# A change to a kernel

A Trainium2 kernel in raw Bass. Each change is traced through the code before it is run; then its result is given, and at the end why.

## The inputs

From the reference program:

~~~python
kernel_name = 'mk_flamingo_gated_d4_seqx_r4_c4c661'
~~~

The reference program's inputs, by name, type and shape:

~~~text
x: float32 [8, 112, 256]
ctx_1024: float32 [8, 375, 256]
fside_BxSxS2_0: float32 [8, 112, 375]
mask_BxSxS2_ik1: int32 [8, 112, 375]
g_xattn: float32 [4]
g_ffn: float32 [4]
L0_xattn_ln1_g: float32 [256]
L0_xattn_ln1_b: float32 [256]
L0_xattn_ln2_g: float32 [256]
L0_xattn_ln2_b: float32 [256]
L0_xattn_Wq: float32 [256, 1024]
L0_xattn_Wkv: float32 [256, 2048]
L0_xattn_Wo: float32 [1024, 256]
L0_ffn_U1: float32 [256, 64]
L0_ffn_V1: float32 [64, 1024]
L0_ffn_b1: float32 [1024]
L0_ffn_U2: float32 [1024, 64]
L0_ffn_V2: float32 [64, 256]
L0_ffn_b2: float32 [256]
L1_xattn_Wq: float32 [256, 256]
L1_xattn_Wkv: float32 [256, 512]
L1_ffn_W_r: float32 [256, 256]
L1_ffn_W_k: float32 [256, 256]
L1_ffn_W_v: float32 [256, 256]
L1_ffn_mu_r: float32 [256]
L1_ffn_mu_k: float32 [256]
L2_xattn_wq_k: float32 [256, 256]
L2_xattn_wq_b: float32 [256]
L2_xattn_wk_k: float32 [256, 256]
L2_xattn_wk_b: float32 [256]
L2_xattn_wv_k: float32 [256, 256]
L2_xattn_wv_b: float32 [256]
L2_xattn_wo_k: float32 [256, 256]
L2_xattn_wo_b: float32 [256]
L2_ffn_wg: float32 [8, 256]
L2_ffn_w1: float32 [8, 1024, 256]
L2_ffn_w3: float32 [8, 1024, 256]
L2_ffn_w2: float32 [8, 256, 1024]
L3_xattn_Wq: float32 [256, 256]
L3_xattn_bq: float32 [256]
L3_xattn_Wk: float32 [256, 256]
L3_xattn_bk: float32 [256]
L3_xattn_Wv: float32 [256, 256]
L3_xattn_bv: float32 [256]
L3_xattn_Wo: float32 [256, 256]
L3_xattn_bo: float32 [256]
L3_ffn_ln1_g: float32 [256]
L3_ffn_ln1_b: float32 [256]
L3_ffn_w1: float32 [1024, 256]
L3_ffn_b1: float32 [1024]
L3_ffn_ln2_g: float32 [1024]
L3_ffn_ln2_b: float32 [1024]
L3_ffn_w2: float32 [256, 1024]
L3_ffn_b2: float32 [256]
~~~

## The kernel

This version passes the check below. Parts that the changes do not touch are left out, as marked.

~~~python
from contextlib import ExitStack
import concourse.bass as bass
from concourse import mybir
ALU = mybir.AluOpType
ACT = mybir.ActivationFunctionType
AX = mybir.AxisListType.X
F32 = mybir.dt.float32
F32R = mybir.dt.float32r
BF16 = mybir.dt.bfloat16
I32 = mybir.dt.int32
P = 128
B = 8
T = 112
S2 = 375
D = 256
DC = D // P
R = B * T
# ... lines 18 to 27 left out
    def __init__(self, nc, ctx, st, phase, words=ARENA, side="left"):
        self.nc, self.ctx, self.phase, self.words = nc, ctx, phase, words
        self.arena = ctx.enter_context(nc.sbuf_tensor(f"{phase}_arena", [P, words], F32, side=side)) if words else None
        self.banks = st["banks"]
        self.at, self.bank = 0, 0
        self.used = st["semaphores"]
    def sb(self, name, shape, dt=F32):
        size = 1
# ... lines 36 to 50 left out
    def ps(self, name, banks=1):
        first = self.bank
        self.bank += banks
        assert self.bank <= 8
        return self.banks[:, first, :] if banks == 1 else self.banks[:, first:first + banks, :]
    def sem(self, name):
        self.used.append(self.nc.alloc_semaphore(name=f"{self.phase}_{name}"))
        return self.used[-1]
def recycle_semaphores(nc, st, most=90):
# ... lines 60 to 63 left out
def split_product(pe, out, stationary, moving, start, stop):
    (sh, sl), (mh, ml) = stationary, moving
    pe.matmul(out, sh, mh, start=start, stop=False)
    pe.matmul(out, sh, ml, start=False, stop=False)
    return pe.matmul(out, sl, mh, start=False, stop=stop)
def broadcast_rows(ap, rows):
    return bass.AP(tensor=ap.tensor, offset=ap.offset, ap=[[0, rows], *[list(d) for d in ap.ap]])
# ... lines 71 to 76 left out
    def __init__(self, m, st, twice=False):
        st["turn"], st["ahead"], st["powered"] = 1 - st["turn"], self.ROWS, self.ROWS
        self.x, self.half, self.twice = st["x"], st["half"], twice
        self.stats, self.mv, self.ve, self.rstd = st["norms"][st["turn"]]
        self.stats_done, self.mv_done, self.ve_done = m.sem("f_stats_done"), m.sem("f_mv_done"), m.sem("f_ve_done")
# ... lines 82 to 91 left out
    def gather(self, dve, b):
        dve.wait_ge(self.stats_done, b + 1)
        dve.bn_aggr(self.mv[:, b, :], self.stats[:, b, :]).then_inc(self.mv_done, 1)
    def power(self, pool):
        rows = slice(0, self.ROWS)
# ... lines 97 to 99 left out
    def __init__(self, m, st, out, banks, twice=False, affine=None, place=None):
        self.x, self.ident, self.out = st["x"], st["ident"], out
# ... lines 102 to 104 left out
        self.xn = place if place is not None else m.sb("n_xn", [T, B, D])
# ... lines 106 to 120 left out
        rest = slice(self.powered, B)
        pool.wait_ge(self.ve_done, 1)
        pool.tensor_tensor(self.rstd[:, rest], self.ve[:, rest], self.half[:, rest], ALU.pow).then_inc(self.rstd_done, 1)
    def vector_statistics(self, dve):
        for n, b in enumerate(range(self.ahead, B)):
            dve.bn_stats(self.stats[:, b, :], self.x[:, b, :]).then_inc(self.stats_done, 1)
        for n, b in enumerate(range(self.ahead, B)):
            dve.wait_ge(self.stats_done, n + 1)
            dve.bn_aggr(self.mv[:, b, :], self.stats[:, b, :]).then_inc(self.mv_done, 1)
        dve.wait_ge(self.mv_done, B - self.ahead)
        add_epsilon(dve, self.ve[:, self.ahead:B], self.mv[:, self.ahead:B, 1], self.twice).then_inc(self.ve_done, 1)
# ... lines 132 to 139 left out
    def vector_output(self, dve):
        self.vector_rows(dve)
        self.vector_turned(dve)
# ... lines 143 to 162 left out
def narrow_attention(nc, st, phase, io, wq, wk, wv, wo, qb, kb, vb, ob, group=None, mask=None, gate=0, next_twice=False, spare=None):
    x, ident, tg, banks = st["x"], st["ident"], st["tanh_g"], st["banks"]
# ... lines 165 to 187 left out
    ordered = first + [later[n] for n in sorted(later)]
    place = {p: j for j, p in enumerate(ordered)}
# ... lines 190 to 198 left out
        raw = [m.sb(f"raw{u}", [P, DC, S2]) for u in range(2)]
# ... lines 200 to 202 left out
        xs, qm = m.sb("xs", [P, DC, R]), m.sb("qm", [P, DC, 2, R])
# ... lines 204 to 210 left out
        total, inv = m.sb("total", [T, 2, H]), m.sb("inv", [T, 2, H])
# ... lines 212 to 222 left out
        raw_loaded = [m.sem(f"raw_loaded{u}") for u in range(2)]
# ... lines 224 to 227 left out
        w_high = {n: m.sem(f"w_{n}_high") for n in "kv"}
        w_low = {n: m.sem(f"w_{n}_low") for n in "kv"}
# ... lines 230 to 238 left out
        norm = Normalized(m, st, xs, [banks[:, j, :] for j in range(4)])
# ... lines 240 to 500 left out
            def low_weights(n):
                dve.wait_ge(w_high[n], 1)
                dve.tensor_tensor(w_parts[n][1][:], w_raw[n], w_parts[n][0][:].bitcast(F32),
                                  ALU.subtract).then_inc(w_low[n], 1)
# ... lines 505 to 644 left out
def wide_attention(nc, st, phase, xT, io, wq, wk, wv, wo, latent_gb, ctx_gb, gate=0):
    x, ident, tg, headmask, banks = st["x"], st["ident"], st["tanh_g"], st["headmask"], st["banks"]
# ... lines 647 to 649 left out
    INNER, MC, STEPS = wq.shape[1], 8, 8
    PAIRS = STEPS * B
    SCALE = 0.125
    AHEAD, KR, PR = 3, 4, 3
# ... lines 654 to 660 left out
        rest = [("V", g % STEPS, g // STEPS)] if g < PAIRS else []
# ... lines 662 to 670 left out
    ordered = first + [p for keys, rest in steps for p in keys + rest]
    place = {p: j for j, p in enumerate(ordered)}
# ... lines 673 to 679 left out
        xs = [m.rounded(f"x_{k}", [P, DC, R]) for k in ("high", "low")]
# ... lines 681 to 686 left out
        raw = m.sb("raw", [P, DC, S2])
        rows = [m.sb(f"rows{u}", [CR, 3, D]) for u in range(2)]
# ... lines 689 to 693 left out
        negmax, total, inv = (m.sb(n, [T, 4, 2]) for n in ("negmax", "total", "inv"))
# ... lines 695 to 700 left out
        w_high = {n: m.sem(f"w_{n}_high") for n in "kqv"}
        w_low = {n: m.sem(f"w_{n}_low") for n in "kqv"}
        rows_loaded = [m.sem(f"rows_loaded{u}") for u in range(2)]
        small_loaded, cleared, evened = m.sem("small_loaded"), m.sem("cleared"), m.sem("evened")
        x_loaded, g_loaded, tanh_made, ident_made = (m.sem(n) for n in ("x_loaded", "g_loaded", "tanh_made", "ident_made"))
        ctx_high, ctx_low, lat_copied, x_high, x_low = (m.sem(n) for n in (
            "ctx_high", "ctx_low", "lat_copied", "x_high", "x_low"))
# ... lines 708 to 714 left out
        norm = Normalized(m, st, xT, [banks[:, j, :] for j in range(4)], True, latent_gb,
                          late_place[0:T, 0:B * D].rearrange("t (b d) -> t b d", b=B))
# ... lines 717 to 855 left out
            def turn(n):
                for s in range(2):
                    pe.wait_ge(p_ready, 2 * n + s + 1)
                    if n:
                        pe.wait_ge(pt_copied, 2 * n - 1 + s)
                    for c in range(NC):
                        mm = pe.transpose(psT[s][0:SZ, c * T:(c + 1) * T], prob[n % PR][s][:, SZ * c:SZ * c + SZ],
                                          ident[0:T, 0:T])
                    mm.then_inc(t_ready, 1)
# ... lines 865 to 933 left out
            def low_weights(n):
                dve.wait_ge(w_high[n], 1)
                dve.tensor_tensor(w_parts[n][1][:], w_raw[n], w_parts[n][0][:].bitcast(F32),
                                  ALU.subtract).then_inc(w_low[n], 1)
# ... lines 938 to 1076 left out
def single_attention(nc, st, phase, io, wq, wk, wv, gate=1):
    x, ident, tg, banks = st["x"], st["ident"], st["tanh_g"], st["banks"]
    NC = 3
    SCALE = 1.0 / 16
    ctxT, ctx_rows = io["ctxT"], io["ctx"]
    with ExitStack() as ctx:
        m = Memory(nc, ctx, st, phase, words=ARENA)
        mix = m.sb("mix", [P, DC, D])
        xs, qs = (m.sb(n, [P, DC, R]) for n in ("xs", "qs"))
        wqs, wks, wvs, wqT, wkT = (m.sb(n, [P, DC, D]) for n in ("wq", "wk", "wv", "wqT", "wkT"))
        raw = [m.sb(f"raw{b}", [P, DC, S2]) for b in range(B)]
        rows = [m.sb(f"rows{b}", [CR, NC, D]) for b in range(B)]
# ... lines 1089 to 1091 left out
        negmax, total, inv, gain = (m.sb(n, [T, B]) for n in ("negmax", "total", "inv", "gain"))
        psS, psT, psU, psV = ([banks[:, 2 * n + u, :] for u in range(2)] for n in range(4))
        wq_loaded, wk_loaded, wv_loaded = (m.sem(n) for n in ("wq_loaded", "wk_loaded", "wv_loaded"))
        raw_loaded, rows_loaded = ([m.sem(f"{n}{b}") for b in range(B)] for n in ("raw_loaded", "rows_loaded"))
# ... lines 1096 to 1102 left out
        norm = Normalized(m, st, xs, [banks[:, j, :] for j in range(4)])
# ... lines 1104 to 1125 left out
        def _(pe):
# ... lines 1127 to 1144 left out
            def turn(b):
                pe.wait_ge(exp_done, b + 1)
                if b > 1:
                    pe.wait_ge(t_moved, b - 1)
                for c in range(NC):
                    mm = pe.transpose(psT[b % 2][0:CR, c * T:(c + 1) * T], prob[b % 2][:, CR * c:CR * c + CR],
                                      ident[0:T, 0:T])
                mm.then_inc(t_ready, 1)
# ... lines 1153 to 1281 left out
def low_rank_ffn(nc, st, xT, io, gate=4):
# ... lines 1283 to 1285 left out
    with ExitStack() as ctx:
# ... lines 1287 to 1301 left out
        y_ready, y_added = m.sem("y_ready"), m.sem("y_added")
        norm = Normalized(m, st, xT, psA)
# ... lines 1304 to 1321 left out
        def _(pe):
# ... lines 1323 to 1343 left out
            for b in range(B):
                pe.wait_ge(q_copied, b // (B // 2) + 1)
                after(pe, y_added, b - 3)
                pe.matmul(psA[b % 4][0:T, 0:D], qT[:, b * T:(b + 1) * T], v2[:],
                          start=True, stop=True).then_inc(y_ready, 1)
# ... lines 1349 to 1357 left out
        def _(dve):
# ... lines 1359 to 1368 left out
            for b in range(B):
                dve.wait_ge(y_ready, b + 1)
# ... lines 1371 to 1375 left out
def shift_ffn(nc, st, xT, io, gate=5):
    x, tg = st["x"], st["tanh_g"]
    with ExitStack() as ctx:
# ... lines 1379 to 1381 left out
        rest = m.sb("rest", [P, 2, DC])
# ... lines 1383 to 1394 left out
        norm = Normalized(m, st, xT, psA)
# ... lines 1396 to 1408 left out
        def _(dve):
# ... lines 1410 to 1413 left out
            dve.tensor_scalar(rest[:], mu[:], -1.0, 1.0, ALU.mult, ALU.add).then_inc(rest_made, 1)
# ... lines 1415 to 1465 left out
        def _(act):
# ... lines 1467 to 1469 left out
            for b in range(B):
                act.wait_ge(r_ready, b + 1)
# ... lines 1472 to 1480 stand in the diff
        def place(*shape):
            words = 1
            for n in shape:
                words *= n
            view = scratch[0:T, self.at:self.at + words]
            self.at += words
            names = "abcd"[:len(shape)]
            if len(shape) > 1:
                view = view.rearrange(f"t ({' '.join(names)}) -> t {' '.join(names)}", **dict(zip(names, shape)))
# ... lines 1490 to 1496 stand in the diff
        self.one = m.sb("r_one", [T, 2, B, E])
        self.rev, self.before = m.sb("r_rev", [T, B, E]), m.sb("r_before", [T, E, E])
        self.row_at, self.starts = m.sb("r_row_at", [T, size]), m.sb("r_starts", [T, blocks + 2])
# ... lines 1500 to 1503 left out
        self.top, self.itop, self.max, self.sum, self.inv = (m.sb(f"r_{n}", [T, B]) for n in (
            "top", "itop", "max", "sum", "inv"))
        self.best, self.first = m.sb("r_best", [T, 2, B]), m.sb("r_first", [T, 2, B])
# ... lines 1507 to 1513 stand in the diff
        self.lists = m.sb("r_lists", [T, 2 * B, 2, blocks], BF16)
        self.token_f = m.sb("r_token_f", [P, size // P, blocks])
        self.token = m.sb("r_token", [P, size // P, blocks], I32)
# ... lines 1517 to 1527 stand in the diff
    def gpsimd(self, pool):
        E, s = self.E, self.s_consts
# ... lines 1530 to 1555 left out
    def tensor_count(self, pe):
        E = self.E
# ... lines 1558 to 1566 left out
    def tensor_lists(self, pe):
        W = 2 * self.blocks
        for h in range(self.size // P):
            for n in range(2 * B):
                pe.wait_ge(self.s_hot_made, n + 1)
# ... lines 1572 to 1577 stand in the diff
        act.wait_ge(self.s_shifted_done, 1)
        act.activation(self.e, self.shifted, ACT.Exp, scale=CAP).then_inc(self.s_e_done, 1)
    def vector(self, dve):
        E, K, step = self.E, self.blocks, self.s_step
        count = [0]
        def stepped(op):
            op.then_inc(step, 1)
            count[0] += 1
        def settle():
            dve.wait_ge(step, count[0])
# ... lines 1588 to 1593 left out
        dve.tensor_tensor(self.shifted, self.capped, wide(self.max), ALU.subtract).then_inc(self.s_shifted_done, 1)
# ... lines 1595 to 1620 left out
        settle()
        dve.tensor_scalar(self.best, self.best, self.st["tanh_g"][0:T, self.gate:self.gate + 1], None, ALU.mult
# ... lines 1623 to 1630 stand in the diff
        stepped(dve.tensor_tensor(self.before_more, self.before, self.more.unsqueeze(1).to_broadcast([T, E, E]), ALU.mult))
        settle()
# ... lines 1633 to 1647 left out
        dve.tensor_copy(self.expert, self.expert_f).then_inc(self.s_expert_made, 1)
        dve.tensor_copy(self.slot_index, self.slot).then_inc(self.s_slot_made, 1)
# ... lines 1650 to 1658 left out
        stepped(dve.tensor_scalar(self.lists[:, :, 1, :], self.inside, self.t_at, None, ALU.mult))
        settle()
# ... lines 1661 to 1684 stand in the diff
        m = Memory(nc, ctx, st, "f2", words=ARENA - 12 * SLAB - 4 * DC * SIZE - 4 * IC * SIZE)
        up_w = [[m.rounded(f"up{u}_{k}", [P, 2, DC, I]) for k in ("high", "low")] for u in range(2)]
# ... lines 1687 to 1721 stand in the diff
                return [w[:].rearrange("p c d -> p (c d)") for w in down_w[k % 2]]
# ... lines 1723 to 1770 stand in the diff
            low_weights(pool, 0, 0, 4)
            low_weights(pool, 0, 1, 4)
            pool.wait_ge(x_stored, 16)
            pool.wait_ge(norm.turned, 2 * DC)
# ... lines 1775 to 1789 stand in the diff
                                            bass.IndirectOffsetOnAxis(routing.slot_index[:, B * k + b:B * k + b + 1], 0)
                                            ).then_inc(got_loaded[b], 16)
# ... lines 1792 to 1954 stand in the diff
                    if k:
                        dve.wait_ge(added, 2 * b + 1)
                    dve.scalar_tensor_tensor(x[:, b, :], got[:, k, b, :], routing.best[:, k, b:b + 1], x[:, b, :],
                                             ALU.mult, ALU.add).then_inc(added, 1)
# ... lines 1959 to 1967 stand in the diff
                if b + 2 < B:
                    gathered(b + 2)
                returned(b)
                if b:
                    dve.wait_ge(finished, b)
                    follow.row(dve, b - 1)
ROUND = 1.5 * 2.0 ** 23
class QuantizedWeights:
    QUARTERS = 4
    def __init__(self, nc, ctx, st, io):
        self.io = io
        self.HID = HID = io["L3_ffn_w1T"].shape[1]
        self.HC = HID // P
        SLAB = DC * HID
        self.slab = SLAB
        m = Memory(nc, ctx, dict(st, semaphores=[]), "qw", words=3 * SLAB + 3 * HID + 3 * D + P + 44, side="right")
# ... lines 1984 to 1988 left out
        self.total, self.mean, self.scale = (m.sb(n, [P, 2]) for n in ("total", "mean", "scale"))
# ... lines 1990 to 2001 left out
    def scalar(self, act, j):
# ... lines 2003 to 2005 left out
        part = slice(h * self.slab // 2, (h + 1) * self.slab // 2)
# ... lines 2007 to 2012 left out
    def vector(self, dve, ps, tg):
        dve.tensor_reduce(self.total, ps[:, 0:4].rearrange("p (k h) -> p k h", h=2), AX, ALU.add).then_inc(self.step, 1)
        dve.wait_ge(self.step, 1)
        dve.tensor_scalar(self.mean, self.total, 1.0 / (D * self.HID), 1e-5, ALU.mult, ALU.max).then_inc(self.step, 1)
        dve.wait_ge(self.step, 2)
        dve.reciprocal(self.scale, self.mean).then_inc(self.scaled, 1)
        dve.tensor_scalar(self.gained, self.mean[:, 1:2], tg, None, ALU.mult).then_inc(self.step, 1)
# ... lines 2020 to 2023 left out
    def gpsimd(self, pool, j):
        op, piece = j % 3, j // 3
        k, f = piece // self.QUARTERS, piece % self.QUARTERS
        part = slice(f * self.slab // self.QUARTERS, (f + 1) * self.slab // self.QUARTERS)
# ... lines 2028 to 2039 left out
    STEPS = 6 * QUARTERS
def quantized_ffn(nc, st, qw, out, gate=7):
    x, ident = st["x"], st["ident"]
    HID, HC = qw.HID, qw.HC
    q1 = qw.q[0].rearrange("p (c n) -> p c n", c=DC)
    q2 = qw.q[1].rearrange("p (c n) -> p c n", c=HC)
    with ExitStack() as ctx:
        m = Memory(nc, ctx, st, "f3", words=26000)
        norm = Normalized(m, st, None, [], twice=True)
# ... lines 2049 to 2056 left out
        total, negmean, spread, ve, rstd = (m.sb(n, [T, B]) for n in ("total", "negmean", "spread", "ve", "rstd"))
        psU = [m.ps(f"psU{j}", 2) for j in range(2)]
        psX = m.ps("psX")[:, 0:DC * T].rearrange("p (c t) -> p c t", t=T)
        psZ = m.ps("psZ", 2)[:, :, 0:HC // 2 * T].rearrange("p k (c t) -> p k c t", t=T)
        psY = m.ps("psY")
        h_step, h_ready, h_undone, h_whole, h_turned, h_moved, h_diag = (m.sem(n) for n in (
# ... lines 2063 to 2067 left out
        y_ready, y_added, stored = m.sem("y_ready"), m.sem("y_added"), m.sem("stored")
# ... lines 2069 to 2076 left out
        def _(pool):
            def diagonal(place, undo, b, undone, sem, busy):
# ... lines 2079 to 2081 left out
                pool.tensor_scalar(place[b % 2], ident[0:T, 0:T], undo[:, b:b + 1], None, ALU.mult).then_inc(sem, 1)
# ... lines 2083 to 2094 left out
        def _(pe):
            def turn_rows(b):
# ... lines 2097 to 2101 left out
                mm.then_inc(h_turned, 1)
# ... lines 2103 to 2109 left out
            def up(b):
                pe.wait_ge(h_moved, b + 1)
                for f in range(2):
                    for c in range(DC):
                        mm = pe.matmul(psU[b % 2][0:T, f, :], hT[b % 2][:, c, :], q1[:, c, 512 * f:512 * f + 512],
                                       start=False, stop=(c == DC - 1))
                mm.then_inc(u_ready, 1)
            def turn_hidden(b):
                pe.wait_ge(z_whole, b + 1)
                if b:
                    pe.wait_ge(z_moved, b)
                for c in range(HC):
                    mm = pe.transpose(psZ[:, c // (HC // 2), c % (HC // 2), :], z[b % 3][:, c * P:(c + 1) * P],
                                      ident[0:T, 0:T])
                mm.then_inc(z_turned, 1)
            def down(b):
                pe.wait_ge(z_diag, b + 1)
                if b:
                    pe.wait_ge(y_added, b)
                pe.matmul(psY[0:T, 0:D], diag2[b % 2], qw.b2, start=True, stop=False)
                pe.wait_ge(z_moved, b + 1)
                for c in range(HC):
                    mm = pe.matmul(psY[0:T, 0:D], zT[b % 2][:, c, :], q2[:, c, :],
                                   start=False, stop=(c == HC - 1))
                mm.then_inc(y_ready, 1)
# ... lines 2135 to 2151 left out
        def _(act):
# ... lines 2153 to 2161 left out
            def gelu(b):
                act.wait_ge(u_ready, b + 1)
                if b > 2:
                    act.wait_ge(z_turned, b - 2)
                act.activation(z[b % 3], psU[b % 2][0:T, :, :].rearrange("t f n -> t (f n)"), ACT.Gelu,
                               scale=back1[:, b:b + 1], accum_out=total[:, b:b + 1]).then_inc(gelu_done, 1)
# ... lines 2168 to 2204 left out
        def _(dve):
            def rows(b):
# ... lines 2207 to 2270 left out
def flamingo_program(nc, io, out, layers=range(8)):
    with ExitStack() as ctx:
        def sb(name, shape):
            return ctx.enter_context(nc.sbuf_tensor(name, shape, F32))
        st = dict(x=sb("x", [T, B, D]), ident=sb("ident", [P, P]), tanh_g=sb("tanh_g", [P, 8]),
                  headmask=sb("headmask", [P, 8]),
                  banks=ctx.enter_context(nc.psum_tensor("banks", [P, 8, 512], F32)),
# ... lines 2278 to 2280 left out
        xT = sb("xT", [P, DC, R])
# ... lines 2282 to 2317 left out
        elif name in swap:
# ... lines 2319 to 2322 left out
def kernel(**inputs):
# ... lines 2324 to 2329 left out
    io = {name: nc.dram_tensor(f"in_{name}", a.shape, _mybir.dt.from_np(a.dtype), kind="ExternalInput").ap()
# ... lines 2331 to 2335 left out
~~~

## The check

Each version is built for the chip and then run in the instruction-level simulator with its race detector on. The run must end, and the outputs must be finite and agree with the reference within bounds. A version can fail by a data race, a semaphore race, a deadlock, NaN or inf, wrong values, a read of memory that it has not written, or a refusal by the build. The simulator fills memory that was never written with NaN and refuses most reads of bytes that still belong to an earlier tile.

## Change 1, to the kernel above

~~~diff
--- before.py
+++ after.py
@@ -1472,9 +1472,10 @@
                 act.activation(r[:, b, :], psR[b % 4][0:T, 0:D], ACT.Sigmoid).then_inc(r_done, 1)
 CAP = 30.0
 class Assignment:
-    def __init__(self, m, st, xT, wgT, ps, size, blocks, gate=6):
+    def __init__(self, m, st, xT, wgT, ps, size, blocks, late, gate=6):
         self.wgT, self.xT, self.st, self.gate = wgT, xT, st, gate
-        self.size, self.blocks = size, blocks
+        self.size, self.blocks, self.late = size, blocks, late
+        self.spans = (R + size - 1) // size
         self.E = E = wgT.shape[1]
         scratch = xT[:].rearrange("p c r -> p (c r)")
         self.at = 0
@@ -1490,7 +1491,7 @@
             return view
         (self.capped, self.shifted, self.e, self.p, self.eq1, self.w1, self.p2, self.eq2, self.w2,
          self.base) = (place(B, E) for n in range(10))
-        self.over, self.before_more, self.picked = place(E, 3), place(E, E), place(2, B, E)
+        self.over, self.before_more, self.picked = place(E, self.spans - 1), place(E, E), place(2, B, E)
         self.reached, self.inside = place(2 * B, blocks + 1), place(2 * B, blocks)
         assert self.at <= scratch.shape[1]
         self.wg = m.sb("r_wg", [P, DC, E])
@@ -1507,7 +1508,9 @@
         self.more, self.start, self.last = (m.sb(f"r_{n}", [T, E]) for n in ("more", "start", "last"))
         self.slot, self.block_of, self.row = (m.sb(f"r_{n}", [T, 2 * B]) for n in ("slot", "block_of", "row"))
         self.row_b = m.sb("r_row_b", [T, size], BF16)
-        self.last_w, self.last_weight = m.sb("r_last_w", [T, 2, B]), m.sb("r_last_weight", [T, B])
+        self.part = [m.sb(f"r_part{j}", [T, 2 * B], BF16) for j in range(3)]
+        self.remain = [m.sb(f"r_remain{j}", [T, 2 * B]) for j in range(2)]
+        self.weights, self.slot_weight = m.sb("r_weights", [T, 2 * B, 3, late], BF16), m.sb("r_slot_weight", [P, late])
         self.slot_index = m.sb("r_slot_index", [T, 2 * B], I32)
         self.passed, self.expert_f = m.sb("r_passed", [1, blocks, E - 1]), m.sb("r_expert_f", [1, blocks])
         self.expert = m.sb("r_expert", [1, blocks], I32)
@@ -1517,11 +1520,14 @@
         self.psL = ps[0:T, 0:B * E].rearrange("p (b e) -> p b e", e=E)
         self.psC = ps[0:T, B * E:2 * B * E + E]
         self.psT = ps[:, 256:256 + size // P * 2 * blocks]
+        self.psW = ps[:, 384:384 + 3 * late]
         (self.s_loaded, self.s_consts, self.s_l_ready, self.s_capped_done, self.s_shifted_done, self.s_e_done,
          self.s_step, self.s_sel_made, self.s_counted, self.s_expert_made, self.s_hot_made, self.s_listed,
-         self.s_token_made, self.s_slot_made, self.s_weighted) = (m.sem(f"r_{n}") for n in (
+         self.s_token_made, self.s_slot_made, self.s_weighted, self.s_parts_made, self.s_weights_listed,
+         self.s_slot_weighted) = (m.sem(f"r_{n}") for n in (
              "loaded", "consts", "l_ready", "capped_done", "shifted_done", "e_done", "step", "sel_made", "counted",
-             "expert_made", "hot_made", "listed", "token_made", "slot_made", "weighted"))
+             "expert_made", "hot_made", "listed", "token_made", "slot_made", "weighted", "parts_made", "weights_listed",
+             "slot_weighted"))
         self.hot = None
     def sync(self, sp):
         sp.dma_start(self.wg[:], self.wgT.rearrange("(c p) e -> p c e", p=P)).then_inc(self.s_loaded, 16)
@@ -1572,6 +1578,12 @@
                 mm = pe.matmul(self.psT[:, h * W:(h + 1) * W], self.hot[:, n, P * h:P * h + P],
                                self.lists[:, n].rearrange("t s k -> t (s k)"), start=(n == 0), stop=(n == 2 * B - 1))
         mm.then_inc(self.s_listed, 1)
+    def tensor_weights(self, pe):
+        pe.wait_ge(self.s_parts_made, 3)
+        for n in range(2 * B):
+            mm = pe.matmul(self.psW, self.hot[:, n, 0:P], self.weights[:, n].rearrange("t j h -> t (j h)"),
+                           start=(n == 0), stop=(n == 2 * B - 1))
+        mm.then_inc(self.s_weights_listed, 1)
     def scalar(self, act):
         act.wait_ge(self.s_l_ready, 1)
         act.activation(self.capped, self.psL, ACT.Tanh, scale=1.0 / CAP).then_inc(self.s_capped_done, 1)
@@ -1623,8 +1635,8 @@
                           ).then_inc(self.s_weighted, 1)
         dve.wait_ge(self.s_counted, 1)
         total = self.psC[:, B * E:(B + 1) * E]
-        stepped(dve.tensor_tensor(self.over, total.unsqueeze(2).to_broadcast([T, E, 3]),
-                                  self.starts[:, 1:4].unsqueeze(1).to_broadcast([T, E, 3]), ALU.is_gt))
+        stepped(dve.tensor_tensor(self.over, total.unsqueeze(2).to_broadcast([T, E, self.spans - 1]),
+                                  self.starts[:, 1:self.spans].unsqueeze(1).to_broadcast([T, E, self.spans - 1]), ALU.is_gt))
         settle()
         stepped(dve.tensor_reduce(self.more, self.over, AX, ALU.add))
         settle()
@@ -1661,24 +1673,36 @@
         for n in range(2 * B):
             dve.tensor_scalar(self.hot[:, n, :], self.row_b, self.row[:, n:n + 1], None, ALU.is_equal
                               ).then_inc(self.s_hot_made, 1)
-        stepped(dve.tensor_tensor(self.last_w, self.inside[:, :, K - 1].rearrange("t (k b) -> t k b", k=2), self.best,
-                                  ALU.mult))
-        settle()
-        dve.tensor_tensor(self.last_weight, self.last_w[:, 0, :], self.last_w[:, 1, :], ALU.add
-                          ).then_inc(self.s_weighted, 1)
         dve.wait_ge(self.s_listed, 1)
         stepped(dve.tensor_reduce(self.token_f, self.psT.rearrange("p (h s k) -> p h k s", s=2, k=K), AX, ALU.add))
         settle()
         dve.tensor_scalar(self.token, self.token_f, -1.0, 0.0, ALU.add, ALU.max).then_inc(self.s_token_made, 1)
+        whole = self.best.rearrange("t k b -> t (k b)")
+        dve.wait_ge(self.s_weighted, 1)
+        for j in range(3):
+            stepped(dve.tensor_copy(self.part[j], whole))
+            settle()
+            if j < 2:
+                stepped(dve.tensor_tensor(self.remain[j], whole, self.part[j], ALU.subtract))
+                whole = self.remain[j]
+                settle()
+            dve.tensor_tensor(self.weights[:, :, j, :], self.inside[:, :, K - self.late:K],
+                              self.part[j].unsqueeze(2).to_broadcast([T, 2 * B, self.late]), ALU.mult
+                              ).then_inc(self.s_parts_made, 1)
+        dve.wait_ge(self.s_weights_listed, 1)
+        dve.tensor_reduce(self.slot_weight, self.psW.rearrange("p (j h) -> p h j", j=3), AX, ALU.add
+                          ).then_inc(self.s_slot_weighted, 1)
 def sparse_ffn(nc, st, xT, io):
     x, ident = st["x"], st["ident"]
     E, _, I = io["L2_ffn_w1T"].shape
     IC = I // P
-    SIZE = 256
-    HALVES = SIZE // P
+    SIZE = P
     BLOCKS = (2 * R + E * SIZE - 1) // SIZE
-    GROUPS = IC // 2
+    LATE = 2
+    HI = I // 2
+    QC = HI // P
     SLAB = DC * I
+    RING = 5
     rows_dram = nc.dram_tensor("f2_rows", (R, D), F32).ap()
     y_dram = nc.dram_tensor("f2_y", (BLOCKS * SIZE, D), F32).ap()
     with ExitStack() as ctx:
@@ -1687,35 +1711,35 @@
         down_w = [[m.rounded(f"down{u}_{k}", [P, IC, D]) for k in ("high", "low")] for u in range(2)]
         xs = [[m.rounded(f"x{u}_{k}", [P, DC, SIZE]) for k in ("high", "low")] for u in range(2)]
         hs = [[m.rounded(f"h{u}_{k}", [P, IC, SIZE]) for k in ("high", "low")] for u in range(2)]
-        raw_place = m.sb("raw", [P, 3 * SLAB])
-        raw = [raw_place[:, j * SLAB:(j + 1) * SLAB] for j in range(3)]
-        gel_place = m.sb("gel", [P, 4 * 2 * SIZE])
-        gel, gated = ([gel_place[:, (2 * n + j) * 2 * SIZE:(2 * n + j + 1) * 2 * SIZE] for j in range(2)] for n in range(2))
+        raw_place = m.sb("raw", [P, RING * SLAB])
+        raw = [raw_place[:, j * SLAB:(j + 1) * SLAB] for j in range(RING)]
+        gel_place = m.sb("gel", [P, 4 * HI])
+        gel, gated = ([gel_place[:, (2 * n + j) * HI:(2 * n + j + 1) * HI] for j in range(2)] for n in range(2))
         zeros = m.sb("zeros", [P, D])
-        rows_place = m.sb("rows", [P, 4 * HALVES * D])
-        rows, ys = ([rows_place[:, (2 * n + j) * HALVES * D:(2 * n + j + 1) * HALVES * D].rearrange(
-            "p (h d) -> p h d", h=HALVES) for j in range(2)] for n in range(2))
+        rows_place = m.sb("rows", [P, B * D])
+        rows, ys = ([rows_place[:, (2 * n + j) * D:(2 * n + j + 1) * D] for j in range(2)] for n in range(2))
         got = raw_place[0:T, 0:2 * B * D].rearrange("t (k b d) -> t k b d", k=2, b=B)
         xn = rows_place[0:T, :].rearrange("t (b d) -> t b d", b=B)
-        ps1, ps3 = ([m.ps(f"{n}_{j}") for j in range(3)] for n in ("ps1", "ps3"))
+        ps1, ps3, psH = ([m.ps(f"{n}_{j}") for j in range(2)] for n in ("ps1", "ps3", "psH"))
         psX, psY = m.ps("psX"), m.ps("psY")
-        spread = xT[:].rearrange("p c r -> p (c r)").rearrange("p (h r) -> p h r", h=HALVES)
-        back = [ps1[0], ps1[1], ps3[0], ps3[1]]
-        norm = Normalized(m, st, xT, ps1 + ps3[:1], place=xn)
+        spread = xT[:].rearrange("p c r -> p (c r)").rearrange("p (h r) -> p h r", h=LATE)
+        back = ps1 + ps3
+        norm = Normalized(m, st, xT, ps1 + ps3, place=xn)
         follow = Following(m, st)
         st["powered"] = 0
-        routing = Assignment(m, st, xT, io["L2_ffn_wgT"], psY, SIZE, BLOCKS)
-        routing.hot = gel_place[0:T, :].bitcast(BF16).rearrange("t (n s) -> t n s", n=2 * B)
-        raw_loaded, w_high, w_low = ([m.sem(f"{n}{j}") for j in range(3)] for n in ("raw_loaded", "w_high", "w_low"))
+        routing = Assignment(m, st, xT, io["L2_ffn_wgT"], psY, SIZE, BLOCKS, LATE)
+        routing.hot = gel_place[0:T, :].bitcast(BF16)[:, 0:2 * B * SIZE].rearrange("t (n s) -> t n s", n=2 * B)
+        raw_loaded = [m.sem(f"raw_loaded{j}") for j in range(RING)]
+        w_high, w_low = ([m.sem(f"{n}{j}") for j in range(3)] for n in ("w_high", "w_low"))
         rows_loaded, y_stored = ([m.sem(f"{n}{j}") for j in range(2)] for n in ("rows_loaded", "y_stored"))
         got_loaded = [m.sem(f"got_loaded{b}") for b in range(B)]
         x_stored, x_turned, x_high, x_low = (m.sem(n) for n in ("x_stored", "x_turned", "x_high", "x_low"))
         up_ready, gel_done, gated_done = m.sem("up_ready"), m.sem("gel_done"), m.sem("gated_done")
-        h_high, h_low = m.sem("h_high"), m.sem("h_low")
-        y_ready, y_moved, added = m.sem("y_ready"), m.sem("y_moved"), m.sem("added")
+        h_turned, h_high, h_low = m.sem("h_turned"), m.sem("h_high"), m.sem("h_low")
+        y_ready, y_moved, late_moved, added, finished = (m.sem(n) for n in (
+            "y_ready", "y_moved", "late_moved", "added", "finished"))
         zeroed, zeros_stored, placed, spread_made, back_ready = (m.sem(n) for n in (
             "zeroed", "zeros_stored", "placed", "spread_made", "back_ready"))
-        last_moved, finished = m.sem("last_moved"), m.sem("finished")
         block = ctx.enter_context(nc.Block())
         def slab_parts(k, s):
             if s == 2:
@@ -1723,48 +1747,50 @@
             return [w[:, s].rearrange("p c i -> p (c i)") for w in up_w[k % 2]]
         def low_weights(eng, k, s, parts=1):
             high, rest = slab_parts(k, s)
+            whole = raw[(3 * k + s) % RING]
             eng.wait_ge(w_high[s], k + 1)
+            if k == 1:
+                eng.wait_ge(w_low[s], 1)
             for j in range(parts):
                 part = slice(j * SLAB // parts, (j + 1) * SLAB // parts)
-                op = eng.tensor_tensor(rest[:, part], raw[s][:, part], high[:, part].bitcast(F32), ALU.subtract)
+                op = eng.tensor_tensor(rest[:, part], whole[:, part], high[:, part].bitcast(F32), ALU.subtract)
             op.then_inc(w_low[s], 1)
         @block.sync
         def _(sp):
             def load(k, e):
                 for s, z in enumerate(("L2_ffn_w1T", "L2_ffn_w3T", "L2_ffn_w2T")):
-                    if k:
-                        sp.wait_ge(w_low[s], k)
-                    sp.dma_start(raw[s].rearrange("p (c i) -> p c i", c=DC if s < 2 else IC),
+                    n = 3 * k + s
+                    if n >= RING:
+                        sp.wait_ge(w_low[(n - RING) % 3], (n - RING) // 3 + 1)
+                    sp.dma_start(raw[n % RING].rearrange("p (c i) -> p c i", c=DC if s < 2 else IC),
                                  io[z][bass.ds(e, 1)].rearrange("e (c p) i -> p (e c) i", p=P)
-                                 ).then_inc(raw_loaded[s], 16)
+                                 ).then_inc(raw_loaded[n % RING], 16)
             def store(k):
                 sp.wait_ge(y_moved, k + 1)
-                sp.dma_start(y_dram[k * SIZE:(k + 1) * SIZE, :].rearrange("(h p) d -> p h d", p=P), ys[k % 2]
-                             ).then_inc(y_stored[k % 2], 16)
+                sp.dma_start(y_dram[k * SIZE:(k + 1) * SIZE, :], ys[k % 2]).then_inc(y_stored[k % 2], 16)
             routing.sync(sp)
             load(0, 0)
             sp.wait_ge(norm.xn_done, B)
             sp.dma_start(rows_dram.rearrange("(b t) d -> t b d", b=B), xn).then_inc(x_stored, 16)
             sp.wait_ge(zeroed, 1)
-            sp.dma_start(y_dram[(BLOCKS - 1) * SIZE:BLOCKS * SIZE, :].rearrange("(h p) d -> p h d", p=P),
+            sp.dma_start(y_dram[(BLOCKS - LATE) * SIZE:BLOCKS * SIZE, :].rearrange("(h p) d -> p h d", p=P),
                          bass.AP(tensor=zeros.tensor, offset=zeros.offset,
-                                 ap=[list(zeros.ap[0]), [0, HALVES], list(zeros.ap[1])])).then_inc(zeros_stored, 16)
+                                 ap=[list(zeros.ap[0]), [0, LATE], list(zeros.ap[1])])).then_inc(zeros_stored, 16)
             sp.wait_ge(routing.s_expert_made, 1)
-            sp.wait_ge(rows_loaded[0], 16 * HALVES)
-            for k in range(1, BLOCKS + 2):
-                if k < BLOCKS:
-                    load(k, sp.value_load(routing.expert[0:1, k:k + 1], min_val=0, max_val=E - 1))
-                if k > 2:
+            sp.wait_ge(rows_loaded[0], 16)
+            for k in range(1, BLOCKS):
+                load(k, sp.value_load(routing.expert[0:1, k:k + 1], min_val=0, max_val=E - 1))
+                if k > 2 and k - 3 < BLOCKS - LATE:
                     store(k - 3)
+            store(BLOCKS - LATE - 1)
         @block.gpsimd
         def _(pool):
             def gather(k):
                 if k > 1:
                     pool.wait_ge(x_turned, k - 1)
-                for h in range(HALVES):
-                    pool.indirect_dma_start(rows[k % 2][:, h, :], None, rows_dram,
-                                            bass.IndirectOffsetOnAxis(routing.token[:, h, k:k + 1], 0)
-                                            ).then_inc(rows_loaded[k % 2], 16)
+                pool.indirect_dma_start(rows[k % 2], None, rows_dram,
+                                        bass.IndirectOffsetOnAxis(routing.token[:, 0, k:k + 1], 0)
+                                        ).then_inc(rows_loaded[k % 2], 16)
             norm.gpsimd_power(pool)
             routing.gpsimd(pool)
             pool.memset(zeros, 0.0).then_inc(zeroed, 1)
@@ -1775,15 +1801,18 @@
             pool.wait_ge(routing.s_token_made, 1)
             gather(0)
             gather(1)
-            for h in range(HALVES):
+            pool.wait_ge(routing.s_slot_weighted, 1)
+            for h in range(LATE):
                 pool.iota(spread[:, h, :], [[1, R]], base=1, channel_multiplier=0,
                           allow_small_or_imprecise_dtypes=True).then_inc(placed, 1)
-            for k in range(2, BLOCKS):
-                gather(k)
+            for k in range(1, BLOCKS):
+                if k + 1 < BLOCKS:
+                    gather(k + 1)
+                low_weights(pool, k, 2, 4)
             pool.wait_ge(zeros_stored, 16)
             for j in range(2):
                 pool.wait_ge(w_low[j], BLOCKS)
-                pool.wait_ge(y_stored[j], 16 * ((BLOCKS - j) // 2))
+                pool.wait_ge(y_stored[j], 16 * ((BLOCKS - LATE + 1 - j) // 2))
             for b in range(B):
                 for k in range(2):
                     pool.indirect_dma_start(got[:, k, b, :], None, y_dram,
@@ -1792,163 +1821,158 @@
         @block.tensor
         def _(pe):
             def turn(k):
-                pe.wait_ge(rows_loaded[k % 2], 16 * HALVES * (k // 2 + 1))
+                pe.wait_ge(rows_loaded[k % 2], 16 * (k // 2 + 1))
                 if k:
                     pe.wait_ge(x_low, k)
                 for c in range(DC):
-                    for h in range(HALVES):
-                        mm = pe.transpose(psX[:, (HALVES * c + h) * P:(HALVES * c + h + 1) * P],
-                                          rows[k % 2][:, h, c * P:(c + 1) * P], ident[:])
+                    mm = pe.transpose(psX[:, c * P:(c + 1) * P], rows[k % 2][:, c * P:(c + 1) * P], ident[:])
                 mm.then_inc(x_turned, 1)
-            def up(k, g):
-                n = GROUPS * k + g
-                if g == 0:
+            def up(k, j):
+                n = 2 * k + j
+                if j == 0:
                     pe.wait_ge(x_low, k + 1)
-                    pe.wait_ge(w_low[0], k + 1)
-                    pe.wait_ge(w_low[1], k + 1)
-                if n > 2:
-                    pe.wait_ge(gated_done, n - 2)
+                if n > 1:
+                    pe.wait_ge(gated_done, n - 1)
                 for s, ps in enumerate((ps1, ps3)):
-                    for i in range(2):
-                        at = P * (2 * g + i)
-                        for c in range(DC):
-                            mm = split_product(pe, ps[n % 3][:, i * SIZE:(i + 1) * SIZE],
-                                               [w[:, s, c, at:at + P] for w in up_w[k % 2]],
-                                               [z[:, c, :] for z in xs[k % 2]], start=(c == 0), stop=(c == DC - 1))
+                    if j == 0:
+                        pe.wait_ge(w_low[s], k + 1)
+                    for c in range(DC):
+                        mm = split_product(pe, ps[n % 2], [z[:, c, :] for z in xs[k % 2]],
+                                           [w[:, s, c, j * HI:(j + 1) * HI] for w in up_w[k % 2]],
+                                           start=(c == 0), stop=(c == DC - 1))
                 mm.then_inc(up_ready, 1)
-            def down(k, h):
-                pe.wait_ge(h_low, GROUPS * (k + 1))
+            def turn_hidden(n):
+                pe.wait_ge(gated_done, n + 1)
+                if n > 1:
+                    pe.wait_ge(h_low, n - 1)
+                for c in range(QC):
+                    mm = pe.transpose(psH[n % 2][:, c * P:(c + 1) * P], gated[n % 2][:, c * P:(c + 1) * P], ident[:])
+                mm.then_inc(h_turned, 1)
+            def down(k):
+                pe.wait_ge(h_low, 2 * k + 2)
                 pe.wait_ge(w_low[2], k + 1)
-                if h == 0 and k:
+                if k > BLOCKS - LATE:
+                    pe.wait_ge(late_moved, k - (BLOCKS - LATE))
+                elif k:
                     pe.wait_ge(y_moved, k)
-                if h == 0 and not k:
-                    pe.wait_ge(routing.s_token_made, 1)
+                else:
+                    pe.wait_ge(routing.s_slot_weighted, 1)
                 for c in range(IC):
-                    mm = split_product(pe, psY[:, D * h:D * h + D], [z[:, c, P * h:P * h + P] for z in hs[k % 2]],
+                    mm = split_product(pe, psY[:, 0:D], [z[:, c, :] for z in hs[k % 2]],
                                        [w[:, c, :] for w in down_w[k % 2]], start=(c == 0), stop=(c == IC - 1))
-                if h:
-                    mm.then_inc(y_ready, 1)
+                mm.then_inc(y_ready, 1)
             norm.tensor(pe)
             norm.wait(pe)
             routing.tensor_logits(pe)
             routing.tensor_count(pe)
             routing.tensor_lists(pe)
+            routing.tensor_weights(pe)
             turn(0)
             for k in range(BLOCKS):
-                last = k == BLOCKS - 1
-                for g in range(GROUPS):
-                    up(k, g)
-                    if g == 1 and not last:
-                        turn(k + 1)
-                    if g % 2 and k and not last:
-                        down(k - 1, g // 2)
-                    if g in (0, 1) and last:
-                        down(k - 1, g)
-            down(BLOCKS - 1, 0)
-            down(BLOCKS - 1, 1)
-            pe.wait_ge(spread_made, HALVES)
-            pe.wait_ge(gated_done, GROUPS * BLOCKS)
-            pe.wait_ge(last_moved, 1)
+                up(k, 0)
+                if k:
+                    turn_hidden(2 * k - 1)
+                if k + 1 < BLOCKS:
+                    turn(k + 1)
+                up(k, 1)
+                turn_hidden(2 * k)
+                if k:
+                    down(k - 1)
+            turn_hidden(2 * BLOCKS - 1)
+            down(BLOCKS - 1)
+            pe.wait_ge(spread_made, LATE)
+            pe.wait_ge(gated_done, 2 * BLOCKS)
             for b in range(B):
-                for h in range(HALVES):
+                for h in range(LATE):
+                    if b == 0:
+                        pe.wait_ge(late_moved, h + 1)
                     mm = pe.matmul(back[b // 2][0:T, D * (b % 2):D * (b % 2) + D], spread[:, h, b * T:(b + 1) * T],
-                                   ys[(BLOCKS - 1) % 2][:, h, :], start=(h == 0), stop=(h == HALVES - 1))
+                                   ys[(BLOCKS - LATE + h) % 2], start=(h == 0), stop=(h == LATE - 1))
                 if b % 2:
                     mm.then_inc(back_ready, 1)
         @block.scalar
         def _(act):
             def split(k, s):
-                act.wait_ge(raw_loaded[s], 16 * (k + 1))
+                n = 3 * k + s
+                act.wait_ge(raw_loaded[n % RING], 16 * (n // RING + 1))
                 if k > 1:
                     if s < 2:
-                        act.wait_ge(up_ready, GROUPS * (k - 1))
+                        act.wait_ge(up_ready, 2 * (k - 1))
                     else:
                         act.wait_ge(y_ready, k - 1)
-                act.copy(slab_parts(k, s)[0], raw[s]).then_inc(w_high[s], 1)
+                act.copy(slab_parts(k, s)[0], raw[n % RING]).then_inc(w_high[s], 1)
             def high_rows(k):
                 act.wait_ge(x_turned, k + 1)
                 if k > 1:
-                    act.wait_ge(up_ready, GROUPS * (k - 1))
-                act.copy(xs[k % 2][0][:].rearrange("p c s -> p (c s)"), psX).then_inc(x_high, 1)
+                    act.wait_ge(up_ready, 2 * (k - 1))
+                act.copy(xs[k % 2][0][:].rearrange("p c s -> p (c s)"), psX[:, 0:D]).then_inc(x_high, 1)
+            def gelu(n):
+                act.wait_ge(up_ready, n + 1)
+                if n > 1:
+                    act.wait_ge(gated_done, n - 1)
+                act.activation(gel[n % 2], ps1[n % 2], ACT.Gelu).then_inc(gel_done, 1)
+            def high_hidden(n):
+                k, j = n // 2, n % 2
+                act.wait_ge(h_turned, n + 1)
+                if k > 1 and j == 0:
+                    act.wait_ge(y_ready, k - 1)
+                act.copy(hs[k % 2][0][:, QC * j:QC * (j + 1), :].rearrange("p c s -> p (c s)"), psH[n % 2]
+                         ).then_inc(h_high, 1)
+            def move_late(h):
+                k = BLOCKS - LATE + h
+                act.wait_ge(y_ready, k + 1)
+                act.wait_ge(y_stored[k % 2], 16 * (k // 2))
+                act.copy(ys[k % 2], psY[:, 0:D]).then_inc(late_moved, 1)
             split(0, 0)
             split(0, 1)
             routing.scalar(act)
             split(0, 2)
             high_rows(0)
-            def high_hidden(n):
-                k, g = n // GROUPS, n % GROUPS
-                act.wait_ge(gated_done, n + 1)
-                if k > 1 and g == 0:
-                    act.wait_ge(y_ready, k - 1)
-                act.copy(hs[k % 2][0][:, 2 * g:2 * g + 2, :].rearrange("p c s -> p (c s)"), gated[n % 2]
-                         ).then_inc(h_high, 1)
             for k in range(BLOCKS):
-                for g in range(GROUPS):
-                    n = GROUPS * k + g
-                    act.wait_ge(up_ready, n + 1)
-                    if n > 1:
-                        act.wait_ge(gated_done, n - 1)
-                    act.activation(gel[n % 2], ps1[n % 3], ACT.Gelu).then_inc(gel_done, 1)
-                    if n:
-                        high_hidden(n - 1)
-                    if k + 1 < BLOCKS:
-                        if g == 2:
-                            high_rows(k + 1)
-                        if g < 3:
-                            split(k + 1, g)
-            high_hidden(GROUPS * BLOCKS - 1)
-            act.wait_ge(y_ready, BLOCKS)
-            act.wait_ge(y_stored[(BLOCKS - 1) % 2], 16 * ((BLOCKS - 1) // 2))
-            act.copy(ys[(BLOCKS - 1) % 2].rearrange("p h d -> p (h d)"), psY).then_inc(last_moved, 1)
+                more = k + 1 < BLOCKS
+                if more:
+                    split(k + 1, 0)
+                gelu(2 * k)
+                if k:
+                    high_hidden(2 * k - 1)
+                if more:
+                    split(k + 1, 1)
+                    high_rows(k + 1)
+                gelu(2 * k + 1)
+                high_hidden(2 * k)
+                if more:
+                    split(k + 1, 2)
+                else:
+                    move_late(0)
+            high_hidden(2 * BLOCKS - 1)
+            move_late(1)
         @block.vector
         def _(dve):
             def low_rows(k):
                 dve.wait_ge(x_high, k + 1)
                 high, rest = (z[:].rearrange("p c s -> p (c s)") for z in xs[k % 2])
-                dve.tensor_tensor(rest, psX, high.bitcast(F32), ALU.subtract).then_inc(x_low, 1)
+                dve.tensor_tensor(rest, psX[:, 0:D], high.bitcast(F32), ALU.subtract).then_inc(x_low, 1)
             def gate(n):
                 dve.wait_ge(gel_done, n + 1)
                 if n > 1:
-                    dve.wait_ge(h_low, n - 1)
-                dve.tensor_tensor(gated[n % 2], ps3[n % 3], gel[n % 2], ALU.mult).then_inc(gated_done, 1)
+                    dve.wait_ge(h_turned, n - 1)
+                dve.tensor_tensor(gated[n % 2], ps3[n % 2], gel[n % 2], ALU.mult).then_inc(gated_done, 1)
             def low_hidden(n):
-                k, g = n // GROUPS, n % GROUPS
-                high, rest = (z[:, 2 * g:2 * g + 2, :].rearrange("p c s -> p (c s)") for z in hs[k % 2])
+                k, j = n // 2, n % 2
+                high, rest = (z[:, QC * j:QC * (j + 1), :].rearrange("p c s -> p (c s)") for z in hs[k % 2])
                 dve.wait_ge(h_high, n + 1)
-                dve.tensor_tensor(rest, gated[n % 2], high.bitcast(F32), ALU.subtract).then_inc(h_low, 1)
+                dve.tensor_tensor(rest, psH[n % 2], high.bitcast(F32), ALU.subtract).then_inc(h_low, 1)
             def tokens():
-                for h in range(HALVES):
-                    dve.wait_ge(placed, HALVES)
-                    dve.tensor_scalar(spread[:, h, :], spread[:, h, :], routing.token_f[:, h, BLOCKS - 1:BLOCKS], None,
-                                      ALU.is_equal).then_inc(spread_made, 1)
+                dve.wait_ge(placed, LATE)
+                for h in range(LATE):
+                    at = BLOCKS - LATE + h
+                    dve.tensor_scalar(spread[:, h, :], spread[:, h, :], routing.token_f[:, 0, at:at + 1],
+                                      routing.slot_weight[:, h:h + 1], ALU.is_equal, ALU.mult).then_inc(spread_made, 1)
             def move(k):
                 dve.wait_ge(y_ready, k + 1)
                 if k > 1:
                     dve.wait_ge(y_stored[k % 2], 16 * (k // 2))
-                dve.tensor_copy(ys[k % 2].rearrange("p h d -> p (h d)"), psY).then_inc(y_moved, 1)
-            norm.vector_statistics(dve)
-            norm.vector_output(dve)
-            routing.vector(dve)
-            low_weights(dve, 0, 2)
-            low_rows(0)
-            for k in range(BLOCKS):
-                for g in range(GROUPS):
-                    n = GROUPS * k + g
-                    if g == 2 and k == BLOCKS - 1:
-                        move(k - 1)
-                    gate(n)
-                    if n:
-                        low_hidden(n - 1)
-                    if g == 0 and k > 1:
-                        move(k - 2)
-                    if g == 2 and k + 1 < BLOCKS:
-                        low_rows(k + 1)
-                    if g and k + 1 < BLOCKS:
-                        low_weights(dve, k + 1, g - 1)
-                    if g == 3 and k == 1:
-                        tokens()
-            low_hidden(GROUPS * BLOCKS - 1)
-            dve.wait_ge(routing.s_weighted, 2)
+                dve.tensor_copy(ys[k % 2], psY[:, 0:D]).then_inc(y_moved, 1)
             def gathered(b):
                 dve.wait_ge(got_loaded[b], 32)
                 for k in range(2):
@@ -1959,9 +1983,31 @@
             def returned(b):
                 dve.wait_ge(back_ready, b // 2 + 1)
                 dve.wait_ge(added, 2 * b + 2)
-                dve.scalar_tensor_tensor(x[:, b, :], back[b // 2][0:T, D * (b % 2):D * (b % 2) + D],
-                                         routing.last_weight[:, b:b + 1], x[:, b, :], ALU.mult, ALU.add
-                                         ).then_inc(finished, 1)
+                dve.tensor_tensor(x[:, b, :], back[b // 2][0:T, D * (b % 2):D * (b % 2) + D], x[:, b, :], ALU.add
+                                  ).then_inc(finished, 1)
+            norm.vector_statistics(dve)
+            norm.vector_output(dve)
+            routing.vector(dve)
+            low_weights(dve, 0, 2)
+            low_rows(0)
+            for k in range(BLOCKS):
+                more = k + 1 < BLOCKS
+                if more:
+                    low_weights(dve, k + 1, 0)
+                gate(2 * k)
+                if k:
+                    low_hidden(2 * k - 1)
+                if k > 1:
+                    move(k - 2)
+                if k == 1:
+                    tokens()
+                if more:
+                    low_weights(dve, k + 1, 1)
+                    low_rows(k + 1)
+                gate(2 * k + 1)
+                low_hidden(2 * k)
+            low_hidden(2 * BLOCKS - 1)
+            dve.wait_ge(routing.s_weighted, 1)
             gathered(0)
             gathered(1)
             for b in range(B):
~~~

### Trace

1. Hunks in order.
- `Assignment` gains `late` and `spans`; `over` is sized by `spans - 1`. `last_w` and `last_weight` give way to `part`, `remain`, `weights`, `slot_weight`, a `psW` slice of the `psY` bank, three semaphores and `tensor_weights`.
- `vector` drops the second `s_weighted` increment and adds the weight splitting.
- `sparse_ffn`: `SIZE` 256 to 128, `LATE = 2`, raw ring of 5, smaller `rows`/`ys`, banks 2+2+2+1+1.
- `low_weights` takes its raw slot from the ring and adds a wait at k=1. Sync loads, stores and the zero region change.
- Pool takes slab 2 for k≥1. PE turns the hidden rows; ACT adds `move_late`; DVE is reordered; `returned` adds only.

2. Sizes. `ps1[n % 2]` is a 512-column output fed by HI columns, so HI=512, I=1024, IC=8, SLAB=2048, QC=4. BLOCKS=(1792+128E-1)//128=13+E, formerly 6+E. E comes from `io["L2_ffn_w1T"].shape`; the input list gives `L2_ffn_w1` as [8, 1024, 256]. The PSUM total is 8 banks, which `assert self.bank <= 8` admits.

3. Does SBUF still fit? The rounded tensors shrink by 4·2·128+4·8·128=5120 words, which the arena regains. `raw` grows 4096; `gel_place` stays 2048 and `rows_place` 2048. That leaves 1024 words. `lists` grows 112, `passed` 7(E-1), `weights` 48 and the other additions a few dozen, while `row_at` drops 128. It fits. Scratch in xT for E=8: 640+48+64+128+352+336=1568 of 1792.

4. Are the `psY` slices disjoint? For E=8, `psL` is 0:64, `psC` 64:136, `psT` 256:298, `psW` 384:390. The start of `psW` clears bits only and the `psT` data stays. Could PE write `psW` while DVE reads `psT`? `pe.wait_ge(self.s_parts_made, 3)` follows the `token_f` reduction and its `settle()` on DVE. The `psW` reduction waits `s_weights_listed`, and `down(0)` waits `s_slot_weighted`. No bank conflict.

5. Splitting. `best` is covered by `s_weighted >= 1`. Each `part[j]` settles before `remain[j]` and `weights` use it, and `remain[j]` settles before the next copy. `hot` is bf16 like `weights`; shapes are [112,128] by [112,6] into [128,6]. `hot` needs 2048 bf16 of 4096. Pool's `iota` overwrites `inside` in xT only after `s_slot_weighted`, behind all three `weights` ops.

6. Spans. (896+127)//128=7, so six thresholds `starts[:,1:7]`; the old code had three for 256. This covers an expert holding all 896 tokens.

7. Ring. Load n waits for `w_low` of n-5: n=5 waits `w_low[0]>=1`, n=6 waits `w_low[1]>=1`, n=7 waits `w_low[2]>=1`, n=8 waits `w_low[0]>=2`. ACT waits `16*(n//5+1)` per slot, and a second load on a slot is issued only after low, hence after high, has read it. Slab 0's first increment comes from Pool and later ones from DVE; slab 2's from DVE, then Pool. `if k == 1: eng.wait_ge(w_low[s], 1)` orders the handover.

8. Does the pipeline lock? Iteration k: PE `up(k,0)` needs gate(2k-2); `turn_hidden(2k-1)` needs gate(2k-1) and low_hidden(2k-3); `turn(k+1)` needs low_rows(k). ACT gelu(2k) precedes high_hidden(2k-1), and DVE gate(2k) precedes low_hidden(2k-1), which `down(k-1)` needs. `split(k+1,2)` waits `y_ready>=k`, from that `down(k-1)`. Pool's low(k-1,2) needs split(k-1,2), made one iteration earlier. SP issues load(k) before store(k-3), while move(k-3) is in DVE iteration k-1. Every wait points backwards.

9. Buffer reuse. `gated[n%2]` waits `h_turned>=n-1`; `psH` waits `h_low>=n-1`; `ps1`/`ps3` wait `gated_done>=n-1`; `gel` likewise. `hs` high waits `y_ready>=k-1` and `xs` waits `up_ready>=2(k-1)`. Each DVE op has one PSUM input, so the Trainium skill's PSUM page limit of one is kept.

10. Late blocks. With E=8, BLOCKS=21: stores cover 0..18, moves 0..18, and the counts (20//2, 19//2) are 10 and 9. move_late(0), k=19, waits `y_stored[1]>=144`, nine stores; move_late(1), k=20, waits `y_stored[0]>=160`, ten stores. down(19) waits `y_moved>=19` and down(20) waits `late_moved>=1`. Zeros fill blocks 19 and 20, disjoint from the stores. The back matmuls wait `late_moved` 1 and 2, `spread_made` 2 and `gated_done` 42.

11. Values. `up` gives [token, hidden]; four transposes give hidden chunks 4j..4j+3, matching `down_w`. `spread` is (iota equals token) times slot weight, so late rows arrive weighted; an empty slot has token 0 and matches nothing. Gathered zeros add nothing. `slot_weight` is visible because `placed` follows `s_slot_weighted`.

12. Does `got` overlap a slot still being read? `got` spans 4096 words, ring slots 0 and 1. Pool waits only `w_low[0]` and `w_low[1]`. For E=8 the last n are 60, 61, 62, in slots 0, 1, 2: the first two are slabs 0 and 1, both waited for, and slab 2 sits outside `got`. For E=4, BLOCKS=17 and n=50 is slab 2 in slot 0, read by Pool's own last subtraction with no completion wait before the gather DMA. The input list gives `L2_ffn_w1` as [8, 1024, 256], so E is 8. The 256-column start of `psT` suits E=8.

13. Forecast. The riskiest new access is the final gather into raw slots 0 and 1; the `w_low[j]` waits close it when BLOCKS=21. Everything else traced closes, so a pass is expected, with a race as the residual risk.

Verdict before the run: it passes the check (chance of passing: 75 in 100).

### Result

The version passed the check. It also gave the right result on a Trainium2 chip.

## Why change 1 passed

A near version failed with a semaphore race:

~~~text
SemaphoreRace: DVE (I-13146) increments semaphore 213:f2_w_low0 from 1 to 2 and is not ordered after SP (I-10227)'s wait for it >= 1, which can be met by Pool (I-10651) (incremented it to 1) and also by this update: on hardware the wait may pass after either.
~~~

From that version to this one:

~~~diff
--- before.py
+++ after.py
@@ -1750,4 +1750,6 @@
             whole = raw[(3 * k + s) % RING]
             eng.wait_ge(w_high[s], k + 1)
+            if k == 1:
+                eng.wait_ge(w_low[s], 1)
             for j in range(parts):
                 part = slice(j * SLAB // parts, (j + 1) * SLAB // parts)
~~~

The easiest place to break is the semaphore `w_low[s]`, which two engines increment. Pool makes the first increment for slabs 0 and 1, and DVE makes the rest. For slab 2, DVE goes first and Pool follows.

In the passing kernel the load of block 1 did `sp.wait_ge(w_low[s], k)` before refilling `raw[s]`. The second engine's work was therefore ordered after the first increment, through `raw_loaded` and `w_high`.

With `RING = 5`, load n=3 (k=1, s=0) goes into a fresh slot and waits for no `w_low`. The SP wait for `w_low[0]` >= 1 comes only at n=5. `eng.wait_ge(w_high[s], k + 1)` says nothing of Pool's subtraction, so DVE could increment first.

The near version lacked only `if k == 1:` and `eng.wait_ge(w_low[s], 1)`. Its message names DVE's increment of `f2_w_low0` from 1 to 2 and an SP wait for >= 1 that Pool's or DVE's update could meet. The SP wait is the one before load n=5, the only SP wait for `w_low[0]` >= 1 in the code. Raw slot 0 could then be refilled while Pool still read it; this was not run on a chip.

With the line, DVE's update follows Pool's, so 1 means Pool is done. From k=2 on, each slab has a single incrementer. The deciding rule is that an increment which a `>=` wait did not count, but which could also meet it in place of one it counted, must be ordered after the wait or after the increments that the wait counted; the message shows it broken.

The trace in hindsight. The forecast was right. Step 7 decided it: it names the Pool and DVE handover and the line that orders it, though it does not say that the ring removed the old ordering through the load wait. Step 8 is false in "made one iteration earlier": counted from iteration k, where `down(k-1)` runs, `split(k-1,2)` stands in ACT's iteration k-2, two earlier. The wait still points backwards. Steps 3, 4, 10 and 12 rest on E=8, the first dimension of `L2_ffn_w1` in the input list. Step 12's doubt about E=4 is real arithmetic, 17 blocks with n=50 in slot 0; the pass shows no fault for the shape that ran and leaves E=4 not run.

To carry over. When a buffer becomes a deeper ring, check every semaphore that two engines increment: the old refill wait may have been what ordered the first engine's increment before the second's.
